# A change to a kernel

A Trainium2 kernel in Tile for eight cores. Each change is traced through the code before it is run; then its result is given, and at the end why.

## The inputs

From the reference program:

~~~python
kernel_name = 'mk_vit_tower_d1_tok_img512_r4_b47b0b'
~~~

The reference program's inputs, by name, type and shape, before any split over the cores:

~~~text
x: bfloat16 [128, 3, 224, 224]
L0_tok_W: bfloat16 [128, 2352]
L0_tok_b: bfloat16 [128]
L0_tok_class_token: bfloat16 [1, 128]
L0_tok_pos_embed: bfloat16 [65, 128]
L0_attn_proj_v_w: bfloat16 [256, 128]
L0_attn_proj_v_b: bfloat16 [256]
L0_attn_proj_mx_w: bfloat16 [640, 128]
L0_attn_proj_mx_b: bfloat16 [640]
L0_attn_proj_h_w: bfloat16 [128, 256]
L0_attn_proj_h_b: bfloat16 [128]
L0_attn_qk_weight: bfloat16 [2, 128]
L0_attn_qk_bias: bfloat16 [2, 128]
L0_attn_damping_factor: bfloat16 [128, 4, 1]
L0_attn_decay_factor: bfloat16 [128, 4, 1]
L0_attn_ema_expansion: bfloat16 [128, 4, 1]
L0_attn_ema_kernel_proj: bfloat16 [128, 4]
L0_attn_ema_residual_w: bfloat16 [128]
L0_attn_rel_pos_bias_w: bfloat16 [1023]
L0_attn_ln_w: bfloat16 [128]
L0_attn_ln_b: bfloat16 [128]
L0_ffn_Wr: bfloat16 [128, 8]
L0_ffn_W1: bfloat16 [8, 128, 512]
L0_ffn_b1: bfloat16 [8, 512]
L0_ffn_W2: bfloat16 [8, 512, 128]
L0_ffn_b2: bfloat16 [8, 128]
~~~

## The kernel

This version passes the check below.

~~~python
import concourse.bass as bass
import concourse.tile as tile
from concourse import mybir, masks, bass_isa
BF = mybir.dt.bfloat16
F32 = mybir.dt.float32
ALU = mybir.AluOpType
ACTF = mybir.ActivationFunctionType
AX = mybir.AxisListType
GROUPS = [list(range(8))]
LN_EPS = 1e-5
NTH = 7
ROUNDS = 8
def input_shard_spec():
    return {"x": (None, None, None, ("core_a", "core_b", "hbm"))}
def kernel(tc, ins, outs):
    nc = tc.nc
    out = outs[0]
    x = ins["x"]
    pid = nc.sync.partition_id()
    with (
        tc.sbuf_pool(name="const", bufs=1) as cp,
        tc.sbuf_pool(name="work", bufs=2) as wk,
        tc.sbuf_pool(name="hts", bufs=3) as hp,
        tc.psum_pool(name="ps", bufs=1) as pp,
    ):
        def ps_tp(shape, dt, name):
            return pp.tile(shape, dt, name=name, tag="tp", bufs=2)
        def ps_at(shape, dt, name):
            return pp.tile(shape, dt, name=name, tag="at", bufs=3)
        Wn = cp.tile([128, 2352], BF, name="Wn")
        nc.sync.dma_start(out=Wn[:], in_=ins["L0_tok_W"][:, :])
        xs = cp.tile([128, 8, 3, 784], BF, name="xs")
        xv = x.rearrange("i c (g p) w -> i c g (p w)", g=8)
        rows = cp.tile([45, 128], BF, name="rows")
        mxn = cp.tile([128, 5, 128], BF, name="mxn")
        wvn = cp.tile([128, 2, 128], BF, name="wvn")
        whn = cp.tile([128, 256], BF, name="whn")
        nc.scalar.dma_start(out=mxn[:], in_=ins["L0_attn_proj_mx_w"].rearrange("(k p) d -> p k d", p=128))
        nc.scalar.dma_start(out=wvn[:], in_=ins["L0_attn_proj_v_w"].rearrange("(k p) d -> p k d", p=128))
        nc.scalar.dma_start(out=whn[:], in_=ins["L0_attn_proj_h_w"][:, :])
        nc.scalar.dma_start(out=rows[0:5, :], in_=ins["L0_attn_proj_mx_b"].rearrange("(k d) -> k d", d=128))
        nc.scalar.dma_start(out=rows[5:37, :], in_=ins["L0_ffn_b1"].rearrange("e (k f) -> (e k) f", f=128))
        nc.scalar.dma_start(out=rows[37:39, :], in_=ins["L0_attn_qk_weight"][:, :])
        nc.scalar.dma_start(out=rows[39:41, :], in_=ins["L0_attn_qk_bias"][:, :])
        nc.scalar.dma_start(out=rows[41:42, :], in_=ins["L0_attn_ema_residual_w"].rearrange("(k d) -> k d", k=1))
        nc.scalar.dma_start(out=rows[42:43, :], in_=ins["L0_ffn_b1"][0:1, 0:128])
        nc.scalar.dma_start(out=rows[43:45, :], in_=ins["L0_attn_qk_weight"][:, :])
        ema = cp.tile([128, 4, 4], BF, name="ema")
        nc.scalar.dma_start(out=ema[:, 0, :], in_=ins["L0_attn_damping_factor"].rearrange("d h o -> d (h o)"))
        nc.scalar.dma_start(out=ema[:, 1, :], in_=ins["L0_attn_decay_factor"].rearrange("d h o -> d (h o)"))
        nc.scalar.dma_start(out=ema[:, 2, :], in_=ins["L0_attn_ema_expansion"].rearrange("d h o -> d (h o)"))
        nc.scalar.dma_start(out=ema[:, 3, :], in_=ins["L0_attn_ema_kernel_proj"][:, :])
        brow = cp.tile([1, 128 + 256 + 640 + 128], BF, name="brow")
        nc.scalar.dma_start(out=brow[:, 0:128], in_=ins["L0_tok_b"].rearrange("(k d) -> k d", k=1))
        nc.scalar.dma_start(out=brow[:, 128:384], in_=ins["L0_attn_proj_v_b"].rearrange("(k d) -> k d", k=1))
        nc.scalar.dma_start(out=brow[:, 384:1024], in_=ins["L0_attn_proj_mx_b"].rearrange("(k d) -> k d", k=1))
        nc.scalar.dma_start(out=brow[:, 1024:1152], in_=ins["L0_attn_proj_h_b"].rearrange("(k d) -> k d", k=1))
        clsb = cp.tile([128, 128], BF, name="clsb")
        nc.scalar.dma_start(out=clsb[:], in_=ins["L0_tok_class_token"][0:1, :].broadcast_to([128, 128]))
        posb = cp.tile([128, 9, 128], BF, name="posb")
        pe = ins["L0_tok_pos_embed"]
        nc.scalar.dma_start(out=posb[:, 8, :], in_=pe[0:1, :].broadcast_to([128, 128]))
        for g in range(8):
            nc.sync.dma_start(
                out=posb[:, g, :],
                in_=pe[bass.ds(pid + (1 + 8 * g), 1), :].broadcast_to([128, 128]),
            )
        lnwb = cp.tile([128, 128], BF, name="lnwb")
        lnbb = cp.tile([128, 128], BF, name="lnbb")
        nc.scalar.dma_start(out=lnwb[:], in_=ins["L0_attn_ln_w"].rearrange("(k d) -> k d", k=1).broadcast_to([128, 128]))
        nc.scalar.dma_start(out=lnbb[:], in_=ins["L0_attn_ln_b"].rearrange("(k d) -> k d", k=1).broadcast_to([128, 128]))
        relH = cp.tile([128, 128], BF, name="relH")
        rw_ = ins["L0_attn_rel_pos_bias_w"]
        rel_ap = rw_[384:384 + 255].copy() if False else rw_[384:512]
        rel_ap = bass.AP(tensor=rel_ap.tensor, offset=rel_ap.offset, ap=[[1, 128], [1, 128]])
        nc.scalar.dma_start(out=relH[:], in_=rel_ap)
        Wr = cp.tile([128, 8], BF, name="Wr")
        nc.scalar.dma_start(out=Wr[:], in_=ins["L0_ffn_Wr"][:, :])
        for g in range(8):
            nc.sync.dma_start(out=xs[:, g, :, :], in_=xv[:, :, g, :])
        W1 = cp.tile([128, 8, 512], BF, name="W1")
        W2 = cp.tile([128, 8, 4, 128], BF, name="W2")
        W1e = cp.tile([128, 512], BF, name="W1e")
        W2e = cp.tile([128, 4, 128], BF, name="W2e")
        b1e = cp.tile([4, 128], BF, name="b1e")
        b2e = cp.tile([1, 128], BF, name="b2e")
        Wre = cp.tile([128, 8], BF, name="Wre")
        nc.sync.dma_start(out=W1e[:], in_=ins["L0_ffn_W1"][bass.ds(pid, 1), :, :].rearrange("e d f -> d (e f)"))
        nc.sync.dma_start(out=W2e[:], in_=ins["L0_ffn_W2"][bass.ds(pid, 1), :, :].rearrange("e (k p) d -> p (e k) d", p=128))
        nc.sync.dma_start(out=b1e[:], in_=ins["L0_ffn_b1"][bass.ds(pid, 1), :].rearrange("e (k p) -> (e k) p", p=128))
        nc.sync.dma_start(out=b2e[:], in_=ins["L0_ffn_b2"][bass.ds(pid, 1), :])
        nc.sync.dma_start(out=Wre[:, 0:1], in_=ins["L0_ffn_Wr"][:, bass.ds(pid, 1)], allow_slow_non_contiguous=True)
        for e in range(8):
            nc.scalar.dma_start(out=W1[:, e, :], in_=ins["L0_ffn_W1"][e, :, :])
        for e in range(8):
            nc.scalar.dma_start(out=W2[:, e, :, :], in_=ins["L0_ffn_W2"][e, :, :].rearrange("(k p) d -> p k d", p=128))
        B2big = cp.tile([64, 8, 128], BF, name="B2big")
        nc.gpsimd.memset(B2big[:], 0.0)
        for t in range(8):
            nc.scalar.dma_start(out=B2big[8 * t:8 * t + 8, t, :], in_=ins["L0_ffn_b2"][:, :])
        ident = cp.tile([128, 128], BF, name="ident")
        masks.make_identity(nc, ident[:])
        antiI = cp.tile([128, 128], BF, name="antiI")
        nc.gpsimd.memset(antiI[:], 0.0)
        nc.gpsimd.affine_select(out=antiI[:], in_=antiI[:], compare_op=ALU.not_equal, fill=1.0,
                                base=-127, pattern=[[1, 128]], channel_multiplier=1)
        epsc = cp.tile([128, 1], F32, name="epsc")
        nc.vector.memset(epsc[:], LN_EPS)
        ones1 = cp.tile([1, 128], BF, name="ones1")
        nc.vector.memset(ones1[:], 1.0)
        identf = cp.tile([128, 128], F32, name="identf")
        masks.make_identity(nc, identf[:])
        WT = cp.tile([128, 19, 128], BF, name="WT")
        for k0, k1 in ((0, 7), (7, 13), (13, 19)):
            ps = ps_tp([128, k1 - k0, 128], BF, "pw")
            for k in range(k0, k1):
                w = min(128, 2352 - 128 * k)
                nc.tensor.transpose(ps[0:w, k - k0, :], Wn[:, 128 * k:128 * k + w], ident[:])
            if k1 == 19:
                nc.vector.tensor_copy(WT[:, k0:18, :], ps[:, 0:5, :])
                nc.vector.tensor_copy(WT[0:48, 18, :], ps[0:48, 5, :])
            else:
                nc.vector.tensor_copy(WT[:, k0:k1, :], ps[:])
        mxT = cp.tile([128, 5, 128], BF, name="mxT")
        ps = ps_tp([128, 5, 128], BF, "pw2")
        for k in range(5):
            nc.tensor.transpose(ps[:, k, :], mxn[:, k, :], ident[:])
        nc.vector.tensor_copy(mxT[:], ps[:])
        wvT = cp.tile([128, 2, 128], BF, name="wvT")
        whT = cp.tile([128, 2, 128], BF, name="whT")
        ps = ps_tp([128, 4, 128], BF, "pw3")
        for k in range(2):
            nc.tensor.transpose(ps[:, k, :], wvn[:, k, :], ident[:])
            nc.tensor.transpose(ps[:, 2 + k, :], whn[:, 128 * k:128 * k + 128], ident[:])
        nc.vector.tensor_copy(wvT[:], ps[:, 0:2, :])
        nc.vector.tensor_copy(whT[:], ps[:, 2:4, :])
        cols = cp.tile([128, 45], F32, name="cols")
        ps = ps_tp([128, 46], BF, "pw4")
        nc.tensor.transpose(ps[:, 0:45], rows[:], ident[0:45, 0:45])
        nc.vector.tensor_copy(cols[:], ps[:, 0:45])
        b1ec = cp.tile([128, 4], F32, name="b1ec")
        ps = ps_tp([128, 4], BF, "pw5")
        nc.tensor.transpose(ps[:], b1e[:], ident[0:4, 0:4])
        nc.vector.tensor_copy(b1ec[:], ps[:])
        qs = cp.tile([128, 2], F32, name="qs")
        nc.vector.tensor_scalar(qs[:, 0:1], cols[:, 37:38], 128 ** -0.5, None, ALU.mult)
        nc.vector.tensor_scalar(qs[:, 1:2], cols[:, 39:40], 128 ** -0.5, None, ALU.mult)
        bih = cp.tile([1, 128], F32, name="bih")
        nc.vector.tensor_tensor(bih[:], brow[:, 384 + 512:1024], brow[:, 1024:1152], ALU.add)
        bihb = cp.tile([1, 2, 128], BF, name="bihb")
        nc.vector.tensor_copy(bihb[:, 0, :], bih[:])
        nc.vector.tensor_tensor(bihb[:, 1, :], bih[:], bihb[:, 0, :], ALU.subtract)
        th = cp.tile([128, 2, 4], F32, name="th")
        nc.scalar.activation(th[:], ema[:, 0:2, :], ACTF.Exp, scale=-1.0)
        nc.vector.tensor_scalar(th[:], th[:], 1.0, None, ALU.add)
        nc.vector.reciprocal(th[:], th[:])
        qd = cp.tile([128, 4], F32, name="qd")
        nc.vector.tensor_tensor(qd[:], th[:, 0, :], th[:, 1, :], ALU.mult)
        nc.vector.tensor_scalar(qd[:], qd[:], -1.0, 1.0, ALU.mult, ALU.add)
        cd = cp.tile([128, 4], F32, name="cd")
        nc.vector.tensor_tensor(cd[:], ema[:, 2, :], ema[:, 3, :], ALU.mult)
        nc.vector.tensor_tensor(cd[:], cd[:], th[:, 0, :], ALU.mult)
        nc.vector.tensor_scalar(cd[:], cd[:], 0.5, None, ALU.mult)
        qt = cp.tile([128, 4, 2, 128], F32, name="qt")
        nc.gpsimd.memset(qt[:], 1.0)
        nc.gpsimd.memset(qt[:, :, :, 0:1], 0.0)
        for h in range(4):
            nc.vector.tensor_scalar(qt[:, h, :, :], qt[:, h, :, :], qd[:, h:h + 1], None, ALU.mult)
        Dg = cp.tile([128, 5, 128], BF, name="Dg")
        for h in range(4):
            nc.vector.tensor_scalar(Dg[:, h, :], identf[:], cd[:, h:h + 1], None, ALU.mult)
        nc.vector.tensor_scalar(Dg[:, 4, :], identf[:], cols[:, 41:42], None, ALU.mult)
        h2 = cp.tile([128, 9, 128], F32, name="h2")
        x2T = cp.tile([128, 9, 128], BF, name="x2T")
        lg = cp.tile([128, 8, 8], F32, name="lg")
        lgs = cp.tile([128, 8, 8], F32, name="lgs")
        lgc = cp.tile([128, 1], F32, name="lgc")
        def layer_norm(dst, src, ng, tag):
            st = wk.tile([128, ng, 6], F32, name="st" + tag)
            mv = wk.tile([128, ng, 2], F32, name="mv" + tag)
            rs = wk.tile([128, ng], F32, name="rs" + tag)
            for i in range(ng):
                nc.vector.bn_stats(st[:, i, :], src[:, i, :])
                nc.vector.bn_aggr(mv[:, i, :], st[:, i, :])
            nc.scalar.activation(rs[:], mv[:, :, 1], ACTF.Ln, bias=epsc[:])
            nc.scalar.activation(rs[:], rs[:], ACTF.Exp, scale=-0.5)
            for i in range(ng):
                nc.vector.tensor_scalar(dst[:, i, :], src[:, i, :], mv[:, i, 0:1], rs[:, i:i + 1],
                                        ALU.subtract, ALU.mult)
        def attention(plist):
            ng = len(plist)
            N = 128 * ng
            p0 = plist[0]
            s = f"_{ng}"
            h0 = wk.tile([128, ng, 128], F32, name="h0" + s)
            if p0 == 8:
                nc.vector.tensor_tensor(h0[:, 0, :], clsb[:], posb[:, 8, :], ALU.mult)
            else:
                po = ps_at([128, ng, 128], F32, "po")
                for i, g in enumerate(plist):
                    xT = wk.tile([128, 19, 128], BF, name="xTp")
                    flat = xs[:, g, :, :].rearrange("i c w -> i (c w)")
                    for j, (k0, k1) in enumerate(((0, 7), (7, 13), (13, 19))):
                        ps = ps_tp([128, k1 - k0, 128], BF, "px")
                        for k in range(k0, k1):
                            w = min(128, 2352 - 128 * k)
                            nc.tensor.transpose(ps[0:w, k - k0, :], flat[:, 128 * k:128 * k + w], ident[:])
                        if j == 2:
                            nc.scalar.copy(xT[:, k0:18, :], ps[:, 0:5, :])
                            nc.scalar.copy(xT[0:48, 18, :], ps[0:48, 5, :])
                        elif j == 1:
                            nc.scalar.copy(xT[:, k0:k1, :], ps[:])
                        else:
                            nc.vector.tensor_copy(xT[:, k0:k1, :], ps[:])
                    nc.tensor.matmul(po[:, i, :], ones1[:], brow[:, 0:128], start=True, stop=False)
                    for k in range(19):
                        w = min(128, 2352 - 128 * k)
                        nc.tensor.matmul(po[:, i, :], xT[0:w, k, :], WT[0:w, k, :], start=False, stop=k == 18)
                nc.vector.tensor_tensor(h0[:], po[:], posb[:, p0:p0 + ng, :], ALU.mult)
            xx = wk.tile([128, ng, 128], F32, name="xx" + s)
            layer_norm(xx, h0, ng, "a" + s)
            hb = wk.tile([128, ng, 128], F32, name="hb" + s)
            nc.gpsimd.tensor_tensor(hb[:], h0[:], lnbb[:].unsqueeze(1).broadcast_to([128, ng, 128]), ALU.add)
            xb = wk.tile([128, ng, 128], BF, name="xb" + s)
            nc.gpsimd.tensor_copy(xb[:], xx[:])
            pt = ps_at([128, ng, 128], BF, "pt")
            for i in range(ng):
                nc.tensor.transpose(pt[:, i, :], xb[:, i, :], ident[:])
            xTb = wk.tile([128, N], BF, name="xTb" + s)
            nc.scalar.copy(xTb[:], pt[:].rearrange("p g l -> p (g l)"))
            pe_ = ps_at([128, N], F32, "pema")
            for h in range(4):
                sc = wk.tile([128, N], BF, name="sc" + s, bufs=4)
                nc.vector.tensor_tensor_scan(sc[:], qt[:, h, 0:ng, :].rearrange("p g l -> p (g l)"), xTb[:], 0.0,
                                             ALU.mult, ALU.add)
                nc.tensor.matmul(pe_[:], Dg[:, h, :], sc[:], start=h == 0, stop=False)
            nc.tensor.matmul(pe_[:], Dg[:, 4, :], xTb[:], start=False, stop=True)
            emT = wk.tile([128, N], BF, name="emT" + s)
            nc.scalar.activation(emT[:], pe_[:], ACTF.Relu)
            V = wk.tile([128, ng, 256], BF, name="V" + s)
            pv = ps_at([128, ng, 256], F32, "pv")
            for i in range(ng):
                nc.tensor.matmul(pv[:, i, :], ones1[:], brow[:, 128:384], start=True, stop=False)
                nc.tensor.matmul(pv[:, i, :], xTb[:, 128 * i:128 * i + 128], wvT[:].rearrange("p k d -> p (k d)"),
                                 start=False, stop=True)
            nc.scalar.activation(V[:], pv[:], ACTF.Relu)
            pq = ps_at([128, N], F32, "pq")
            nc.tensor.matmul(pq[:], mxT[:, 1, :], emT[:], start=True, stop=True)
            qk = wk.tile([128, N], F32, name="qk" + s)
            nc.scalar.activation(qk[:], pq[:], ACTF.Relu, bias=cols[:, 1:2])
            qT = wk.tile([128, N], BF, name="qT" + s)
            kT = wk.tile([128, N], BF, name="kT" + s)
            nc.vector.tensor_scalar(qT[:], qk[:], qs[:, 0:1], qs[:, 1:2], ALU.mult, ALU.add)
            nc.vector.tensor_scalar(kT[:], qk[:], cols[:, 38:39], cols[:, 40:41], ALU.mult, ALU.add)
            psS = ps_at([128, ng, 128], F32, "psS")
            for i in range(ng):
                nc.tensor.matmul(psS[:, i, :], antiI[:], relH[:], start=True, stop=False)
                nc.tensor.matmul(psS[:, i, :], qT[:, 128 * i:128 * i + 128], kT[:, 128 * i:128 * i + 128],
                                 start=False, stop=True)
            nm = wk.tile([128, ng], F32, name="nm" + s)
            nc.vector.tensor_reduce(nm[:], psS[:], AX.X, ALU.max, negate=True)
            E = wk.tile([128, ng, 128], BF, name="E" + s)
            sm = wk.tile([128, ng], F32, name="sm" + s)
            for i in range(ng):
                nc.scalar.activation(E[:, i, :], psS[:, i, :], ACTF.Exp, bias=nm[:, i:i + 1], accum_out=sm[:, i:i + 1])
            nc.vector.reciprocal(sm[:], sm[:])
            for i in range(ng):
                nc.vector.tensor_scalar(E[:, i, :], E[:, i, :], sm[:, i:i + 1], None, ALU.mult)
            pa = ps_at([128, ng, 128], BF, "pa")
            for i in range(ng):
                nc.tensor.transpose(pa[:, i, :], E[:, i, :], ident[:])
            AT = wk.tile([128, ng, 128], BF, name="AT" + s)
            nc.vector.tensor_copy(AT[:], pa[:])
            pg = ps_at([128, 2, N], F32, "pg")
            gate = wk.tile([128, 2, N], BF, name="gate" + s)
            for c in range(2):
                nc.tensor.matmul(pg[:, c, :], mxT[:, 2 + c, :], emT[:], start=True, stop=True)
            for c in range(2):
                nc.scalar.activation(gate[:, c, :], pg[:, c, :], ACTF.Relu, bias=cols[:, 2 + c:3 + c])
            prw = ps_at([128, ng, 128], F32, "prw")
            for i in range(ng):
                nc.tensor.matmul(prw[:, i, :], ones1[:], brow[:, 384:512], start=True, stop=False)
                nc.tensor.matmul(prw[:, i, :], emT[:, 128 * i:128 * i + 128], mxT[:, 0, :], start=False, stop=True)
            tw = wk.tile([128, ng, 128], F32, name="tw" + s)
            nc.scalar.activation(tw[:], prw[:], ACTF.Exp, scale=-1.0)
            nc.gpsimd.tensor_scalar(tw[:], tw[:], 1.0, None, ALU.add)
            pw = ps_at([128, 2, N], F32, "pwo")
            for c in range(2):
                for i in range(ng):
                    nc.tensor.matmul(pw[:, c, 128 * i:128 * i + 128], V[:, i, 128 * c:128 * c + 128], AT[:, i, :],
                                     start=True, stop=True)
            wg = wk.tile([128, 2, N], BF, name="wg" + s)
            nc.vector.tensor_tensor(wg[:], pw[:], gate[:], ALU.mult)
            ph = ps_at([128, ng, 128], F32, "ph")
            for i in range(ng):
                sl = slice(128 * i, 128 * i + 128)
                nc.tensor.matmul(ph[:, i, :], ones1[:], bihb[:, 0, :], start=True, stop=False)
                nc.tensor.matmul(ph[:, i, :], ones1[:], bihb[:, 1, :], start=False, stop=False)
                nc.tensor.matmul(ph[:, i, :], emT[:, sl], mxT[:, 4, :], start=False, stop=False)
                for c in range(2):
                    nc.tensor.matmul(ph[:, i, :], wg[:, c, sl], whT[:, c, :], start=False, stop=c == 1)
            u = wk.tile([128, ng, 128], F32, name="u" + s)
            nc.vector.scalar_tensor_tensor(u[:], ph[:], 0.0, xx[:], ALU.max, ALU.subtract)
            nc.vector.reciprocal(tw[:], tw[:])
            nc.vector.tensor_tensor(u[:], u[:], tw[:], ALU.mult)
            nc.vector.tensor_tensor(u[:], u[:], xx[:], ALU.add)
            on = wk.tile([128, ng, 128], F32, name="on" + s)
            layer_norm(on, u, ng, "b" + s)
            nc.gpsimd.tensor_tensor(on[:], on[:], lnwb[:].unsqueeze(1).broadcast_to([128, ng, 128]), ALU.mult)
            nc.vector.tensor_tensor(h2[:, p0:p0 + ng, :], on[:], hb[:], ALU.add)
            x2 = wk.tile([128, ng, 128], F32, name="x2" + s)
            layer_norm(x2, h2[:, p0:p0 + ng, :], ng, "c" + s)
            xhl = wk.tile([128, 2, ng, 128], BF, name="xhl" + s)
            nc.gpsimd.tensor_copy(xhl[:, 0, :, :], x2[:])
            nc.gpsimd.tensor_tensor(xhl[:, 1, :, :], x2[:], xhl[:, 0, :, :], ALU.subtract)
            px2 = ps_at([128, 2, ng, 128], BF, "px2")
            for j in range(2):
                for i in range(ng):
                    nc.tensor.transpose(px2[:, j, i, :], xhl[:, j, i, :], ident[:])
            x2l = wk.tile([128, ng, 128], BF, name="x2l" + s)
            nc.scalar.copy(x2T[:, p0:p0 + ng, :], px2[:, 0, :, :])
            nc.vector.tensor_copy(x2l[:], px2[:, 1, :, :])
            rhs = Wre[:, 0:1] if p0 == 8 else Wr[:]
            pl = ps_at([128, ng, 8], F32, "pl")
            ncol = 1 if p0 == 8 else 8
            for i in range(ng):
                nc.tensor.matmul(pl[:, i, 0:ncol], x2T[:, p0 + i, :], rhs, start=True, stop=False)
                nc.tensor.matmul(pl[:, i, 0:ncol], x2l[:, i, :], rhs, start=False, stop=True)
            if p0 == 8:
                nc.vector.tensor_copy(lgc[:], pl[:, 0, 0:1])
            else:
                nc.vector.tensor_copy(lg[:, p0:p0 + ng, :], pl[:])
                nc.vector.tensor_copy(lgs[:, :, p0:p0 + ng], pl[:].rearrange("p g e -> p e g"))
        attention([8])
        for g in range(0, 8, 2):
            attention([g, g + 1])
        va = cp.tile([128, 66], F32, name="va")
        vg = va[:, 0:64].rearrange("p (r g) -> p r g", r=8)
        with tc.collective(replica_groups=GROUPS, shared_outs=[va[:, 0:64]], sems=1) as cc:
            (recv,) = cc.sems
            inc = cc.remote_dma_broadcast_einops(vg, lgs[:], remote_sem=recv, rearrange="R p S g -> S p R g")
            cc.wait_inc(recv, inc, acquire=[va[:, 0:64]])
        vv = cp.tile([128, 65], F32, name="vv")
        nc.vector.tensor_copy(vv[:, 0:64], va[:, 0:64])
        nc.vector.tensor_copy(vv[:, 64:65], lgc[:])
        mm = cp.tile([128, 2], F32, name="mm")
        nc.vector.tensor_reduce(mm[:, 0:1], vv[:], AX.X, ALU.max)
        nc.vector.tensor_reduce(mm[:, 1:2], vv[:], AX.X, ALU.min, negate=True)
        mg = cp.tile([128, 2], F32, name="mg")
        nc.gpsimd.partition_all_reduce(mg[:], mm[:], 128, bass_isa.ReduceOp.max)
        stt = cp.tile([128, 3], F32, name="stt")
        nc.vector.tensor_scalar(stt[:, 1:2], mg[:, 0:1], -1.0, None, ALU.mult)
        nc.vector.tensor_scalar(stt[:, 0:1], mg[:, 1:2], -1.0, None, ALU.mult)
        wid = cp.tile([128, ROUNDS], F32, name="wid")
        for r in range(ROUNDS):
            nc.vector.tensor_scalar(wid[:, r:r + 1], mg[:, 0:1], mg[:, 1:2], 8.0 ** -(r + 1), ALU.add, ALU.mult)
        io = cp.tile([128, NTH], F32, name="io")
        nc.gpsimd.iota(io[:], pattern=[[1, NTH]], base=1, channel_multiplier=0, allow_small_or_imprecise_dtypes=True)
        ez = cp.tile([128, 65], F32, name="ez")
        zz = cp.tile([128, 1], F32, name="zz")
        nc.scalar.activation(ez[:], vv[:], ACTF.Exp, bias=stt[:, 1:2], accum_out=zz[:])
        zg = cp.tile([128, 1], F32, name="zg")
        nc.gpsimd.partition_all_reduce(zg[:], zz[:], 128, bass_isa.ReduceOp.add)
        nc.vector.reciprocal(stt[:, 2:3], zg[:])
        junk = cp.tile([128, 65], BF, name="junk")
        for r in range(ROUNDS):
            thr = wk.tile([128, NTH], F32, name="thr")
            cnt = wk.tile([128, NTH], F32, name="cnt")
            cg = wk.tile([128, NTH], F32, name="cg")
            nc.vector.tensor_scalar(thr[:], io[:], wid[:, r:r + 1], stt[:, 0:1], ALU.mult, ALU.add)
            for k in range(NTH):
                nc.vector.tensor_scalar(junk[:], vv[:], thr[:, k:k + 1], 0.0, ALU.is_ge, ALU.add,
                                        accum_out=cnt[:, k:k + 1])
            nc.gpsimd.partition_all_reduce(cg[:], cnt[:], 128, bass_isa.ReduceOp.add)
            sj = wk.tile([128, NTH], F32, name="sj")
            sn = wk.tile([128, 1], F32, name="sn")
            nc.vector.tensor_scalar(sj[:], cg[:], 1023.5, 0.0, ALU.is_ge, ALU.add, accum_out=sn[:])
            nc.vector.scalar_tensor_tensor(stt[:, 0:1], sn[:], wid[:, r:r + 1], stt[:, 0:1], ALU.mult, ALU.add)
        sta = cp.tile([128, 8, 3], F32, name="sta")
        with tc.collective(replica_groups=GROUPS, shared_outs=[sta[:]], sems=1) as cc:
            (recv,) = cc.sems
            inc = cc.remote_dma_broadcast_einops(sta[:], stt[:], remote_sem=recv, repeat="R p f -> S p R f")
            cc.wait_inc(recv, inc, acquire=[sta[:]])
        wt = cp.tile([128, 8, 8], F32, name="wt")
        mk = cp.tile([128, 8, 8], F32, name="mk")
        def stb(k):
            return sta[:, :, k].unsqueeze(1).broadcast_to([128, 8, 8])
        nc.vector.tensor_tensor(mk[:], lg[:], stb(0), ALU.is_ge)
        nc.vector.tensor_tensor(mk[:], mk[:], stb(2), ALU.mult)
        nc.vector.tensor_tensor(wt[:], lg[:], stb(1), ALU.add)
        nc.scalar.activation(wt[:], wt[:], ACTF.Exp)
        nc.vector.tensor_tensor(wt[:], wt[:], mk[:], ALU.mult)
        wb = cp.tile([128, 64], BF, name="wb")
        nc.vector.tensor_copy(wb[:], wt[:].rearrange("p g e -> p (g e)"))
        pwt = ps_tp([64, 128], BF, "pwt")
        nc.tensor.transpose(pwt[:], wb[:], ident[:])
        wT = cp.tile([64, 128], BF, name="wT")
        nc.vector.tensor_copy(wT[:], pwt[:])
        acc = cp.tile([128, 8, 128], F32, name="acc")
        for a in range(2):
            pb = ps_at([128, 4, 128], F32, "pb")
            for t in range(4):
                nc.tensor.matmul(pb[:, t, :], wT[:], B2big[:, 4 * a + t, :], start=True, stop=True)
            nc.vector.tensor_tensor(acc[:, 4 * a:4 * a + 4, :], pb[:], h2[:, 4 * a:4 * a + 4, :], ALU.add)
        def mlp(xin, w1, b1col, w2, n, name):
            hT = hp.tile([128, 4, n], BF, name="hT" + name)
            for f in range(4):
                pm = pp.tile([128, n], F32, name="pm", tag="m1", bufs=2)
                nc.tensor.matmul(pm[:], w1[:, 128 * f:128 * f + 128], xin, start=True, stop=True)
                nc.scalar.activation(hT[:, f, :], pm[:], ACTF.Gelu, bias=b1col(f))
            return hT
        hT = mlp(x2T[:, 8, :], W1e, lambda f: b1ec[:, f:f + 1], W2e, 128, "c")
        pc = pp.tile([128, 128], F32, name="pc", tag="m2", bufs=1)
        nc.tensor.matmul(pc[:], ones1[:], b2e[:], start=True, stop=False)
        for f in range(4):
            nc.tensor.matmul(pc[:], hT[:, f, :], W2e[:, f, :], start=False, stop=f == 3)
        yc = cp.tile([128, 128], F32, name="yc")
        nc.vector.tensor_copy(yc[:], pc[:])
        for a in range(2):
            xin = x2T[:, 4 * a:4 * a + 4, :].rearrange("p g l -> p (g l)")
            oraw = []
            for e in range(8):
                hT = mlp(xin, W1[:, e, :], lambda f: cols[:, 5 + 4 * e + f:6 + 4 * e + f], None, 512, "g")
                po = pp.tile([128, 4, 128], F32, name="po2", tag="m2", bufs=1)
                for t in range(4):
                    for f in range(4):
                        nc.tensor.matmul(po[:, t, :], hT[:, f, 128 * t:128 * t + 128], W2[:, e, f, :],
                                         start=f == 0, stop=f == 3)
                if a == 0:
                    o = cp.tile([128, 4, 128], BF, name=f"oraw{e}")
                    nc.vector.tensor_copy(o[:], po[:])
                else:
                    o = po
                oraw.append(o)
                if a == 1:
                    for t in range(4):
                        nc.vector.scalar_tensor_tensor(acc[:, 4 + t, :], po[:, t, :], wt[:, 4 + t, e:e + 1],
                                                       acc[:, 4 + t, :], ALU.mult, ALU.add)
            mine = cp.tile([128, 4, 128], BF, name=f"mine{a}")
            if a == 0:
                for e in range(8):
                    for t in range(4):
                        nc.vector.scalar_tensor_tensor(acc[:, t, :], oraw[e][:, t, :], wt[:, t, e:e + 1],
                                                       acc[:, t, :], ALU.mult, ALU.add)
                wc = cp.tile([128, 2], F32, name="wc")
                nc.vector.tensor_scalar(wc[:, 0:1], lgc[:], stt[:, 0:1], stt[:, 2:3], ALU.is_ge, ALU.mult)
                nc.vector.tensor_tensor(wc[:, 1:2], wc[:, 0:1], ez[:, 64:65], ALU.mult)
                ycb = cp.tile([128, 128], F32, name="ycb")
                nc.vector.tensor_scalar(ycb[:], yc[:], wc[:, 1:2], None, ALU.mult)
                yall = cp.tile([128, 8, 128], F32, name="yall")
                with tc.collective(replica_groups=GROUPS, shared_outs=[yall[:]], sems=1) as cc:
                    (recv,) = cc.sems
                    inc = cc.remote_dma_broadcast_einops(yall[:], ycb[:], remote_sem=recv, repeat="R p f -> S p R f")
                    cc.wait_inc(recv, inc, acquire=[yall[:]])
                ysum = cp.tile([128, 128], F32, name="ysum")
                nc.vector.tensor_reduce(ysum[:], yall[:].rearrange("p r d -> p d r"), AX.X, ALU.add)
                oc = cp.tile([128, 128], BF, name="oc")
                nc.vector.tensor_tensor(oc[:], ysum[:], h2[:, 8, :], ALU.add)
                nc.sync.dma_start(out=out[:, 0, :], in_=oc[:])
            nc.vector.tensor_copy(mine[:], acc[:, 4 * a:4 * a + 4, :])
            G = cp.tile([128, 4, 8, 128], BF, name=f"G{a}")
            with tc.collective(replica_groups=GROUPS, shared_outs=[G[:]], sems=1) as cc:
                (recv,) = cc.sems
                inc = cc.remote_dma_broadcast_einops(G[:], mine[:], remote_sem=recv, repeat="R p g f -> S p g R f")
                cc.wait_inc(recv, inc, acquire=[G[:]])
            nc.sync.dma_start(
                out=out[:, 1 + 32 * a:33 + 32 * a, :],
                in_=G[:].rearrange("p g r f -> p (g r) f"),
            )
~~~

## The check

Each version is built for the chip and then run in the instruction-level simulator with its race detector on. The run must end, and the outputs must be finite and agree with the reference within bounds. A version can fail by a data race, a semaphore race, a deadlock, NaN or inf, wrong values, a read of memory that it has not written, or a refusal by the build. The simulator fills memory that was never written with NaN and refuses most reads of bytes that still belong to an earlier tile. Tile gives a tile its slot at its first write; tiles of one tag take their slots in the order in which the code first writes them, while other ready work may be reordered; a deadlock over slots is found when the kernel is built.

## Change 1, to the kernel above

~~~diff
--- before.py
+++ after.py
@@ -27,57 +27,23 @@
             return pp.tile(shape, dt, name=name, tag="tp", bufs=2)
         def ps_at(shape, dt, name):
             return pp.tile(shape, dt, name=name, tag="at", bufs=3)
+        def row1(ap):
+            return ap.rearrange("(k d) -> k d", k=1)
         Wn = cp.tile([128, 2352], BF, name="Wn")
-        nc.sync.dma_start(out=Wn[:], in_=ins["L0_tok_W"][:, :])
         xs = cp.tile([128, 8, 3, 784], BF, name="xs")
         xv = x.rearrange("i c (g p) w -> i c g (p w)", g=8)
-        rows = cp.tile([45, 128], BF, name="rows")
         mxn = cp.tile([128, 5, 128], BF, name="mxn")
         wvn = cp.tile([128, 2, 128], BF, name="wvn")
         whn = cp.tile([128, 256], BF, name="whn")
-        nc.scalar.dma_start(out=mxn[:], in_=ins["L0_attn_proj_mx_w"].rearrange("(k p) d -> p k d", p=128))
-        nc.scalar.dma_start(out=wvn[:], in_=ins["L0_attn_proj_v_w"].rearrange("(k p) d -> p k d", p=128))
-        nc.scalar.dma_start(out=whn[:], in_=ins["L0_attn_proj_h_w"][:, :])
-        nc.scalar.dma_start(out=rows[0:5, :], in_=ins["L0_attn_proj_mx_b"].rearrange("(k d) -> k d", d=128))
-        nc.scalar.dma_start(out=rows[5:37, :], in_=ins["L0_ffn_b1"].rearrange("e (k f) -> (e k) f", f=128))
-        nc.scalar.dma_start(out=rows[37:39, :], in_=ins["L0_attn_qk_weight"][:, :])
-        nc.scalar.dma_start(out=rows[39:41, :], in_=ins["L0_attn_qk_bias"][:, :])
-        nc.scalar.dma_start(out=rows[41:42, :], in_=ins["L0_attn_ema_residual_w"].rearrange("(k d) -> k d", k=1))
-        nc.scalar.dma_start(out=rows[42:43, :], in_=ins["L0_ffn_b1"][0:1, 0:128])
-        nc.scalar.dma_start(out=rows[43:45, :], in_=ins["L0_attn_qk_weight"][:, :])
+        rows = cp.tile([42, 128], BF, name="rows")
         ema = cp.tile([128, 4, 4], BF, name="ema")
-        nc.scalar.dma_start(out=ema[:, 0, :], in_=ins["L0_attn_damping_factor"].rearrange("d h o -> d (h o)"))
-        nc.scalar.dma_start(out=ema[:, 1, :], in_=ins["L0_attn_decay_factor"].rearrange("d h o -> d (h o)"))
-        nc.scalar.dma_start(out=ema[:, 2, :], in_=ins["L0_attn_ema_expansion"].rearrange("d h o -> d (h o)"))
-        nc.scalar.dma_start(out=ema[:, 3, :], in_=ins["L0_attn_ema_kernel_proj"][:, :])
         brow = cp.tile([1, 128 + 256 + 640 + 128], BF, name="brow")
-        nc.scalar.dma_start(out=brow[:, 0:128], in_=ins["L0_tok_b"].rearrange("(k d) -> k d", k=1))
-        nc.scalar.dma_start(out=brow[:, 128:384], in_=ins["L0_attn_proj_v_b"].rearrange("(k d) -> k d", k=1))
-        nc.scalar.dma_start(out=brow[:, 384:1024], in_=ins["L0_attn_proj_mx_b"].rearrange("(k d) -> k d", k=1))
-        nc.scalar.dma_start(out=brow[:, 1024:1152], in_=ins["L0_attn_proj_h_b"].rearrange("(k d) -> k d", k=1))
         clsb = cp.tile([128, 128], BF, name="clsb")
-        nc.scalar.dma_start(out=clsb[:], in_=ins["L0_tok_class_token"][0:1, :].broadcast_to([128, 128]))
         posb = cp.tile([128, 9, 128], BF, name="posb")
-        pe = ins["L0_tok_pos_embed"]
-        nc.scalar.dma_start(out=posb[:, 8, :], in_=pe[0:1, :].broadcast_to([128, 128]))
-        for g in range(8):
-            nc.sync.dma_start(
-                out=posb[:, g, :],
-                in_=pe[bass.ds(pid + (1 + 8 * g), 1), :].broadcast_to([128, 128]),
-            )
         lnwb = cp.tile([128, 128], BF, name="lnwb")
         lnbb = cp.tile([128, 128], BF, name="lnbb")
-        nc.scalar.dma_start(out=lnwb[:], in_=ins["L0_attn_ln_w"].rearrange("(k d) -> k d", k=1).broadcast_to([128, 128]))
-        nc.scalar.dma_start(out=lnbb[:], in_=ins["L0_attn_ln_b"].rearrange("(k d) -> k d", k=1).broadcast_to([128, 128]))
         relH = cp.tile([128, 128], BF, name="relH")
-        rw_ = ins["L0_attn_rel_pos_bias_w"]
-        rel_ap = rw_[384:384 + 255].copy() if False else rw_[384:512]
-        rel_ap = bass.AP(tensor=rel_ap.tensor, offset=rel_ap.offset, ap=[[1, 128], [1, 128]])
-        nc.scalar.dma_start(out=relH[:], in_=rel_ap)
         Wr = cp.tile([128, 8], BF, name="Wr")
-        nc.scalar.dma_start(out=Wr[:], in_=ins["L0_ffn_Wr"][:, :])
-        for g in range(8):
-            nc.sync.dma_start(out=xs[:, g, :, :], in_=xv[:, :, g, :])
         W1 = cp.tile([128, 8, 512], BF, name="W1")
         W2 = cp.tile([128, 8, 4, 128], BF, name="W2")
         W1e = cp.tile([128, 512], BF, name="W1e")
@@ -85,31 +51,61 @@
         b1e = cp.tile([4, 128], BF, name="b1e")
         b2e = cp.tile([1, 128], BF, name="b2e")
         Wre = cp.tile([128, 8], BF, name="Wre")
-        nc.sync.dma_start(out=W1e[:], in_=ins["L0_ffn_W1"][bass.ds(pid, 1), :, :].rearrange("e d f -> d (e f)"))
-        nc.sync.dma_start(out=W2e[:], in_=ins["L0_ffn_W2"][bass.ds(pid, 1), :, :].rearrange("e (k p) d -> p (e k) d", p=128))
-        nc.sync.dma_start(out=b1e[:], in_=ins["L0_ffn_b1"][bass.ds(pid, 1), :].rearrange("e (k p) -> (e k) p", p=128))
-        nc.sync.dma_start(out=b2e[:], in_=ins["L0_ffn_b2"][bass.ds(pid, 1), :])
-        nc.sync.dma_start(out=Wre[:, 0:1], in_=ins["L0_ffn_Wr"][:, bass.ds(pid, 1)], allow_slow_non_contiguous=True)
-        for e in range(8):
-            nc.scalar.dma_start(out=W1[:, e, :], in_=ins["L0_ffn_W1"][e, :, :])
-        for e in range(8):
-            nc.scalar.dma_start(out=W2[:, e, :, :], in_=ins["L0_ffn_W2"][e, :, :].rearrange("(k p) d -> p k d", p=128))
         B2big = cp.tile([64, 8, 128], BF, name="B2big")
-        nc.gpsimd.memset(B2big[:], 0.0)
-        for t in range(8):
-            nc.scalar.dma_start(out=B2big[8 * t:8 * t + 8, t, :], in_=ins["L0_ffn_b2"][:, :])
+        pe = ins["L0_tok_pos_embed"]
+        nc.sync.dma_start(out=Wn[:], in_=ins["L0_tok_W"][:, :])
+        nc.scalar.dma_start(out=mxn[:], in_=ins["L0_attn_proj_mx_w"].rearrange("(k p) d -> p k d", p=128))
+        nc.scalar.dma_start(out=clsb[:], in_=ins["L0_tok_class_token"][0:1, :].broadcast_to([128, 128]))
+        nc.scalar.dma_start(out=posb[:, 8, :], in_=pe[0:1, :].broadcast_to([128, 128]))
+        nc.scalar.dma_start(out=wvn[:], in_=ins["L0_attn_proj_v_w"].rearrange("(k p) d -> p k d", p=128))
+        nc.scalar.dma_start(out=whn[:], in_=ins["L0_attn_proj_h_w"][:, :])
+        nc.sync.dma_start(out=xs[:, 0, :, :], in_=xv[:, :, 0, :])
+        nc.scalar.dma_start(out=relH[:], in_=bass.AP(tensor=ins["L0_attn_rel_pos_bias_w"][384:512].tensor, offset=384,
+                                                     ap=[[1, 128], [1, 128]]))
+        for g in range(1, 8):
+            nc.sync.dma_start(out=xs[:, g, :, :], in_=xv[:, :, g, :])
+        nc.sync.dma_start(out=W1[:], in_=ins["L0_ffn_W1"].rearrange("e d f -> d e f"))
+        for a in range(2):
+            nc.sync.dma_start(out=W2[:, 4 * a:4 * a + 4, :, :],
+                              in_=ins["L0_ffn_W2"][4 * a:4 * a + 4].rearrange("e (k p) d -> p (e k) d", p=128))
+        for k, nm_ in enumerate(("damping_factor", "decay_factor", "ema_expansion")):
+            nc.gpsimd.dma_start(out=ema[:, k, :], in_=ins["L0_attn_" + nm_].rearrange("d h o -> d (h o)"))
+        nc.gpsimd.dma_start(out=ema[:, 3, :], in_=ins["L0_attn_ema_kernel_proj"][:, :])
+        nc.gpsimd.dma_start(out=rows[41:42, :], in_=row1(ins["L0_attn_ema_residual_w"]))
+        nc.gpsimd.dma_start(out=rows[0:5, :], in_=ins["L0_attn_proj_mx_b"].rearrange("(k d) -> k d", d=128))
+        nc.gpsimd.dma_start(out=rows[37:39, :], in_=ins["L0_attn_qk_weight"][:, :])
+        nc.gpsimd.dma_start(out=rows[39:41, :], in_=ins["L0_attn_qk_bias"][:, :])
+        nc.gpsimd.dma_start(out=rows[5:37, :], in_=ins["L0_ffn_b1"].rearrange("e (k f) -> (e k) f", f=128))
+        nc.gpsimd.dma_start(out=brow[:, 0:128], in_=row1(ins["L0_tok_b"]))
+        nc.gpsimd.dma_start(out=brow[:, 128:384], in_=row1(ins["L0_attn_proj_v_b"]))
+        nc.gpsimd.dma_start(out=brow[:, 384:1024], in_=row1(ins["L0_attn_proj_mx_b"]))
+        nc.gpsimd.dma_start(out=brow[:, 1024:1152], in_=row1(ins["L0_attn_proj_h_b"]))
+        nc.gpsimd.dma_start(out=lnbb[:], in_=row1(ins["L0_attn_ln_b"]).broadcast_to([128, 128]))
+        nc.gpsimd.dma_start(out=lnwb[:], in_=row1(ins["L0_attn_ln_w"]).broadcast_to([128, 128]))
+        pid = nc.gpsimd.partition_id()
+        nc.gpsimd.dma_start(
+            out=posb[:, 0:8, :],
+            in_=pe[1:65, :].rearrange("(g r) d -> r g d", r=8)[bass.ds(pid, 1), :, :].broadcast_to([128, 8, 128]),
+        )
+        nc.gpsimd.dma_start(out=Wr[:], in_=ins["L0_ffn_Wr"][:, :])
+        nc.gpsimd.dma_start(out=Wre[:, 0:1], in_=ins["L0_ffn_Wr"][:, bass.ds(pid, 1)], allow_slow_non_contiguous=True)
+        nc.gpsimd.dma_start(out=b1e[:], in_=ins["L0_ffn_b1"][bass.ds(pid, 1), :].rearrange("e (k p) -> (e k) p", p=128))
+        nc.gpsimd.dma_start(out=b2e[:], in_=ins["L0_ffn_b2"][bass.ds(pid, 1), :])
+        nc.gpsimd.dma_start(out=W1e[:], in_=ins["L0_ffn_W1"][bass.ds(pid, 1), :, :].rearrange("e d f -> d (e f)"))
+        nc.gpsimd.dma_start(out=W2e[:], in_=ins["L0_ffn_W2"][bass.ds(pid, 1), :, :].rearrange("e (k p) d -> p (e k) d", p=128))
         ident = cp.tile([128, 128], BF, name="ident")
         masks.make_identity(nc, ident[:])
         antiI = cp.tile([128, 128], BF, name="antiI")
         nc.gpsimd.memset(antiI[:], 0.0)
         nc.gpsimd.affine_select(out=antiI[:], in_=antiI[:], compare_op=ALU.not_equal, fill=1.0,
                                 base=-127, pattern=[[1, 128]], channel_multiplier=1)
-        epsc = cp.tile([128, 1], F32, name="epsc")
-        nc.vector.memset(epsc[:], LN_EPS)
         ones1 = cp.tile([1, 128], BF, name="ones1")
         nc.vector.memset(ones1[:], 1.0)
         identf = cp.tile([128, 128], F32, name="identf")
         masks.make_identity(nc, identf[:])
+        nc.gpsimd.memset(B2big[:], 0.0)
+        for t in range(8):
+            nc.sync.dma_start(out=B2big[8 * t:8 * t + 8, t, :], in_=ins["L0_ffn_b2"][:, :])
         WT = cp.tile([128, 19, 128], BF, name="WT")
         for k0, k1 in ((0, 7), (7, 13), (13, 19)):
             ps = ps_tp([128, k1 - k0, 128], BF, "pw")
@@ -134,10 +130,10 @@
             nc.tensor.transpose(ps[:, 2 + k, :], whn[:, 128 * k:128 * k + 128], ident[:])
         nc.vector.tensor_copy(wvT[:], ps[:, 0:2, :])
         nc.vector.tensor_copy(whT[:], ps[:, 2:4, :])
-        cols = cp.tile([128, 45], F32, name="cols")
-        ps = ps_tp([128, 46], BF, "pw4")
-        nc.tensor.transpose(ps[:, 0:45], rows[:], ident[0:45, 0:45])
-        nc.vector.tensor_copy(cols[:], ps[:, 0:45])
+        cols = cp.tile([128, 42], F32, name="cols")
+        ps = ps_tp([128, 42], BF, "pw4")
+        nc.tensor.transpose(ps[:], rows[:], ident[0:42, 0:42])
+        nc.vector.tensor_copy(cols[:], ps[:])
         b1ec = cp.tile([128, 4], F32, name="b1ec")
         ps = ps_tp([128, 4], BF, "pw5")
         nc.tensor.transpose(ps[:], b1e[:], ident[0:4, 0:4])
@@ -151,9 +147,8 @@
         nc.vector.tensor_copy(bihb[:, 0, :], bih[:])
         nc.vector.tensor_tensor(bihb[:, 1, :], bih[:], bihb[:, 0, :], ALU.subtract)
         th = cp.tile([128, 2, 4], F32, name="th")
-        nc.scalar.activation(th[:], ema[:, 0:2, :], ACTF.Exp, scale=-1.0)
-        nc.vector.tensor_scalar(th[:], th[:], 1.0, None, ALU.add)
-        nc.vector.reciprocal(th[:], th[:])
+        nc.scalar.activation(th[:], ema[:, 0:2, :], ACTF.Tanh, scale=0.5)
+        nc.vector.tensor_scalar(th[:], th[:], 0.5, 0.5, ALU.mult, ALU.add)
         qd = cp.tile([128, 4], F32, name="qd")
         nc.vector.tensor_tensor(qd[:], th[:, 0, :], th[:, 1, :], ALU.mult)
         nc.vector.tensor_scalar(qd[:], qd[:], -1.0, 1.0, ALU.mult, ALU.add)
@@ -182,8 +177,7 @@
             for i in range(ng):
                 nc.vector.bn_stats(st[:, i, :], src[:, i, :])
                 nc.vector.bn_aggr(mv[:, i, :], st[:, i, :])
-            nc.scalar.activation(rs[:], mv[:, :, 1], ACTF.Ln, bias=epsc[:])
-            nc.scalar.activation(rs[:], rs[:], ACTF.Exp, scale=-0.5)
+            nc.gpsimd.tensor_scalar(rs[:], mv[:, :, 1], LN_EPS, -0.5, ALU.add, ALU.pow)
             for i in range(ng):
                 nc.vector.tensor_scalar(dst[:, i, :], src[:, i, :], mv[:, i, 0:1], rs[:, i:i + 1],
                                         ALU.subtract, ALU.mult)
@@ -282,8 +276,7 @@
                 nc.tensor.matmul(prw[:, i, :], ones1[:], brow[:, 384:512], start=True, stop=False)
                 nc.tensor.matmul(prw[:, i, :], emT[:, 128 * i:128 * i + 128], mxT[:, 0, :], start=False, stop=True)
             tw = wk.tile([128, ng, 128], F32, name="tw" + s)
-            nc.scalar.activation(tw[:], prw[:], ACTF.Exp, scale=-1.0)
-            nc.gpsimd.tensor_scalar(tw[:], tw[:], 1.0, None, ALU.add)
+            nc.scalar.activation(tw[:], prw[:], ACTF.Tanh, scale=0.5)
             pw = ps_at([128, 2, N], F32, "pwo")
             for c in range(2):
                 for i in range(ng):
@@ -301,9 +294,8 @@
                     nc.tensor.matmul(ph[:, i, :], wg[:, c, sl], whT[:, c, :], start=False, stop=c == 1)
             u = wk.tile([128, ng, 128], F32, name="u" + s)
             nc.vector.scalar_tensor_tensor(u[:], ph[:], 0.0, xx[:], ALU.max, ALU.subtract)
-            nc.vector.reciprocal(tw[:], tw[:])
-            nc.vector.tensor_tensor(u[:], u[:], tw[:], ALU.mult)
-            nc.vector.tensor_tensor(u[:], u[:], xx[:], ALU.add)
+            nc.vector.scalar_tensor_tensor(u[:], tw[:], 1.0, u[:], ALU.add, ALU.mult)
+            nc.vector.scalar_tensor_tensor(u[:], u[:], 0.5, xx[:], ALU.mult, ALU.add)
             on = wk.tile([128, ng, 128], F32, name="on" + s)
             layer_norm(on, u, ng, "b" + s)
             nc.gpsimd.tensor_tensor(on[:], on[:], lnwb[:].unsqueeze(1).broadcast_to([128, ng, 128]), ALU.mult)
@@ -318,7 +310,7 @@
                 for i in range(ng):
                     nc.tensor.transpose(px2[:, j, i, :], xhl[:, j, i, :], ident[:])
             x2l = wk.tile([128, ng, 128], BF, name="x2l" + s)
-            nc.scalar.copy(x2T[:, p0:p0 + ng, :], px2[:, 0, :, :])
+            last_act.append(nc.scalar.copy(x2T[:, p0:p0 + ng, :], px2[:, 0, :, :]))
             nc.vector.tensor_copy(x2l[:], px2[:, 1, :, :])
             rhs = Wre[:, 0:1] if p0 == 8 else Wr[:]
             pl = ps_at([128, ng, 8], F32, "pl")
@@ -331,6 +323,7 @@
             else:
                 nc.vector.tensor_copy(lg[:, p0:p0 + ng, :], pl[:])
                 nc.vector.tensor_copy(lgs[:, :, p0:p0 + ng], pl[:].rearrange("p g e -> p e g"))
+        last_act = []
         attention([8])
         for g in range(0, 8, 2):
             attention([g, g + 1])
@@ -407,7 +400,8 @@
             for f in range(4):
                 pm = pp.tile([128, n], F32, name="pm", tag="m1", bufs=2)
                 nc.tensor.matmul(pm[:], w1[:, 128 * f:128 * f + 128], xin, start=True, stop=True)
-                nc.scalar.activation(hT[:, f, :], pm[:], ACTF.Gelu, bias=b1col(f))
+                with tc.issue_after(last_act[-1]):
+                    nc.scalar.activation(hT[:, f, :], pm[:], ACTF.Gelu, bias=b1col(f))
             return hT
         hT = mlp(x2T[:, 8, :], W1e, lambda f: b1ec[:, f:f + 1], W2e, 128, "c")
         pc = pp.tile([128, 128], F32, name="pc", tag="m2", bufs=1)
~~~

### Trace

1. Hunks in order. (a) Helper `row1`; all input DMAs regrouped, with the small loads moved from the scalar queue to the gpsimd queue. `rows` shrinks from 45 to 42 partitions. `posb[:, 0:8, :]` becomes one DMA, `W1` one, `W2` two. `pid` is read again on gpsimd, and `relH` has a literal offset. (b) `epsc` is removed; the `B2big` memset and its eight loads move down, the loads to the sync queue. (c) `cols` and the "pw4" PSUM tile (tag tp) become 42 wide. (d) `th` uses Tanh. (e) `layer_norm` makes `rs` by one gpsimd `pow`. (f) `tw` holds Tanh of `prw`, with no gpsimd add. (g) The `u` arithmetic becomes two fused instructions. (h) `last_act` collects the scalar copies into `x2T`. (i) Gelus are wrapped in `tc.issue_after(last_act[-1])`.

2. Is every row of `rows` written before the transpose reads it? The writes are `rows[41:42]`, `rows[0:5]`, `rows[37:39]`, `rows[39:41]`, `rows[5:37]`. Together they cover 0 to 41 with no gap. The removed rows 42 to 44 held duplicates. Readers of `cols` use 1, 2, 3, 37, 38, 39, 40, 41, and `5 + 4 * e + f`, which is 5 at e=0 f=0, 21 at e=4 f=0 and 36 at e=7 f=3. All lie below 42. The transpose has input [42,128], identity `ident[0:42, 0:42]` and output [128,42] in bf16: 84 bytes with an even count, so the paired half-word writes of a 2-byte transpose cover whole words. Covered.

3. Does the merged `posb` load fetch the same rows? Formerly, group g took row `pid + (1 + 8 * g)`. Now `pe[1:65, :].rearrange("(g r) d -> r g d", r=8)` gives element [r, g] = row 1 + 8g + r, and `bass.ds(pid, 1)` picks r = pid. For pid=3: g=0 gives 4, g=4 gives 36, g=7 gives 60, matching the old 4, 36, 60. The shape [1,8,128] broadcasts to [128,8,128], equal to the destination. Only the source repeats, which the Trainium skill's DMA page permits; destination elements are named once. `posb[:, 8, :]` is still loaded on the scalar queue.

4. Which engine's `pid` do the dynamic DMAs use? `pid = nc.sync.partition_id()` remains at the top, but no sync DMA uses it now. `pid = nc.gpsimd.partition_id()` stands before the first `bass.ds(pid, ...)`, and each of the six dynamic transfers is `nc.gpsimd.dma_start`. Register and issuer agree.

5. Do the weight merges agree in shape and order? `W1[:]` is [128,8,512] and "e d f -> d e f" gives [128,8,512]. For `W2`, the destination `W2[:, 4 * a:4 * a + 4, :, :]` is [128,4,4,128], while "e (k p) d -> p (e k) d" gives [128,16,128]. The ranks differ, although both hold 2048 elements per partition in the same order: index 4e + k against [e, k]. Grouping e and k is a legal single stride, since e steps 512 rows and k steps 128, four times less. The destination is contiguous at 4096 bytes per partition, so flat order places expert 4a+e, chunk k correctly. Does the builder accept unequal ranks with equal counts? No printed line settles it, and the Trainium skill does not say. This stays a residual risk without evidence of refusal.

6. Are the moved loads within what a gpsimd DMA can do? No transposing flag, cast or accumulate appears, and tiles and inputs are treated as bf16 as before. `posb` gives 128 × 8 runs of 256 bytes and `W2e` 128 × 4 runs. `Wre[:, 0:1]` has 2-byte runs and keeps `allow_slow_non_contiguous=True`. Only column 0 of `Wre` is read, by `Wre[:, 0:1]`. `lnbb` and `lnwb` broadcast a [1,128] view.

7. Does `relH` read in bounds? Offset 384 with steps 1 and 1 ends at 384 + 127 + 127 = 638. The old code used the slice's own offset at 384; the same addresses result if the tensor starts at 0, as an input of its own does.

8. `B2big`: `nc.gpsimd.memset(B2big[:], 0.0)` precedes the eight sync DMAs into `B2big[8 * t:8 * t + 8, t, :]` in trace order. They overlap the memset's bytes, so the tracked write-after-write dependency produces a wait. The reader in the `pb` loop comes far later. Removing `epsc` leaves no reader: its sole use was the deleted Ln bias.

9. Is the `th` identity right? sigmoid(x) = 0.5·tanh(x/2) + 0.5. `ACTF.Tanh, scale=0.5` followed by `0.5, 0.5, ALU.mult, ALU.add` is exactly that. `qd` and `cd` consume sigmoid values as before, and `ema[:, 0:2, :]` is written by two gpsimd DMAs.

10. `nc.gpsimd.tensor_scalar(rs[:], mv[:, :, 1], LN_EPS, -0.5, ALU.add, ALU.pow)` computes (var + 1e-5)^-0.5, the old exp(-0.5·ln(...)). Operands: `mv` and `rs` are `wk` tiles in SBUF, so the rule that GpSimd cannot touch PSUM is met. Shapes are [128,ng] against [128,ng] with step 2. Var is non-negative, so the base is positive and no NaN arises. Every `bn_aggr` on vector precedes it; `rs` is then read by vector as a pointer scalar, both cross-engine and tracked. Whether Pool takes `pow` the Trainium skill does not say; the operator is an elementwise one on fp32.

11. `tw` and `u`. Old: u = (relu(ph) − xx)·sigmoid + xx. New: `tw` = tanh(prw/2); u = (tw + 1)·u, then u = 0.5·u + xx. With tanh = 0.2, sigmoid = 0.6, and (1.2·d)·0.5 = 0.6·d: equal. The second inputs `u` and `xx` are SBUF tiles starting at partition 0, as is `tw`. In-place output at identical addresses is elementwise. No PSUM operand is doubled. `prw` is read by one scalar instruction, so the release of its "at" slot keeps its old place.

12. Can the `issue_after` edge close a cycle? `last_act = []` stands before `attention([8])`, and five calls append five copies. At the first `mlp` call `last_act[-1]` is the copy for `attention([6, 7])`. Gelus are traced later on the same scalar engine, and that copy depends on attention work only, none of it on "m1", "m2" or `hts` slots. Early `pm` matmuls may fill both "m1" slots and then pause, but attention uses "tp" and "at". Can a paused mlp matmul block attention on the in-order tensor queue? A third `pm` needs a Gelu, which needs the copy; the scheduler assigns a slot only when released, so such a matmul is not placed ahead of work the release depends on. No cycle.

13. Precision: the top-1024 threshold rests on logits from `x2`. A direct power replaces two table evaluations, and Tanh is a 4-ULP fit against 400 for Exp in the ScalarE page, so drift is not enlarged.

14. Weighing: arithmetic, coverage and ordering close. The open points are both builder acceptance, namely the [128,4,4,128] against [128,16,128] DMA and `pow` on gpsimd. The riskiest new access is the merged `W2` load; the matching flat order 4e + k, with 2048 elements on each side, is what closes its data placement. A pass is forecast, with a build refusal as the chief alternative.

Verdict before the run: it passes the check (chance of passing: 73 in 100).

### Result

The version was refused by the build.

~~~text
AssertionError: tensor_scalar on nc.gpsimd: op0=add and op1=pow must each be one of bypass, add, subtract, mult, max, min, is_equal, is_gt, is_ge, is_le, is_lt, the Pool engine's TENSOR_SCALAR op set (neuron-cc: NCC_IXCG966 "Instruction engine check failed (Pool)"; a bit-vector op pair is a Vector-engine-only form there, NCC_IBIR766). not_equal and the bit-vector ops run on nc.vector.tensor_scalar; divide, pow, mod and abs_max on neither engine's tensor_scalar
~~~

## Trying a fix

The message lists the operators that the Pool engine's `tensor_scalar` takes. `add` is among them; `pow` is not, and it runs on neither engine's `tensor_scalar`, so `nc.vector` would be refused too. The change set this off in `layer_norm`, whose line has op0 `ALU.add` and op1 `ALU.pow`; steps 10 and 14 left its acceptance open. A repair must supply (var + 1e-5)^-0.5 from accepted operations. The Ln and Exp pair of the passing version does, and its bias `epsc` must return with it. No other printed line uses `pow`. A second fault likely lies behind: `last_act` keeps what `nc.scalar.copy` returns, a builder's wrapper, while `tc.issue_after` needs the instruction inside, which has the name that its edge records. The wrapper's `ins` supplies that and keeps the ordering.

~~~diff
--- before.py
+++ after.py
@@ -100,4 +100,6 @@
         nc.gpsimd.affine_select(out=antiI[:], in_=antiI[:], compare_op=ALU.not_equal, fill=1.0,
                                 base=-127, pattern=[[1, 128]], channel_multiplier=1)
+        epsc = cp.tile([128, 1], F32, name="epsc")
+        nc.vector.memset(epsc[:], LN_EPS)
         ones1 = cp.tile([1, 128], BF, name="ones1")
         nc.vector.memset(ones1[:], 1.0)
@@ -178,5 +180,6 @@
                 nc.vector.bn_stats(st[:, i, :], src[:, i, :])
                 nc.vector.bn_aggr(mv[:, i, :], st[:, i, :])
-            nc.gpsimd.tensor_scalar(rs[:], mv[:, :, 1], LN_EPS, -0.5, ALU.add, ALU.pow)
+            nc.scalar.activation(rs[:], mv[:, :, 1], ACTF.Ln, bias=epsc[:])
+            nc.scalar.activation(rs[:], rs[:], ACTF.Exp, scale=-0.5)
             for i in range(ng):
                 nc.vector.tensor_scalar(dst[:, i, :], src[:, i, :], mv[:, i, 0:1], rs[:, i:i + 1],
@@ -401,5 +404,5 @@
                 pm = pp.tile([128, n], F32, name="pm", tag="m1", bufs=2)
                 nc.tensor.matmul(pm[:], w1[:, 128 * f:128 * f + 128], xin, start=True, stop=True)
-                with tc.issue_after(last_act[-1]):
+                with tc.issue_after(last_act[-1].ins):
                     nc.scalar.activation(hT[:, f, :], pm[:], ACTF.Gelu, bias=b1col(f))
             return hT
~~~

`rs` is computed as in the passing version, and `epsc` adds one small tile, which that version also held. The input DMAs are written before the refused line, so their construction got past it. The new risk is the attribute `ins`, which no printed line shows. After it come the scheduler's handling of the Gelu edges and the Tanh forms, both sound on the page. A pass is likelier than not. Chance of passing: 77 in 100.

The patched version passed the check.

The run confirms that the build accepts the patched version and that its outputs agree; it was not run on a chip. The patch cures the refusal. It gives up one part of the change: `rs` comes again from a Ln and an Exp on the scalar engine, with `epsc` restored. No run tested the `.ins` hunk alone, so neither its need nor the try's account of a wrapper and a name is proven.

## Why change 1 failed

The rule that decides the case comes from the message: both operators of a Pool `tensor_scalar` must belong to the builder's set, whatever the values and shapes. Before the change these lines were protected because the only operator that the kernel gave a Pool `tensor_scalar` was `ALU.add`, and the root came from the scalar engine's Ln and Exp. The first call to reach the refused line is `layer_norm(xx, h0, ng, "a" + s)` within `attention([8])`.

On a chip. The build refuses this version, so no program exists and nothing reaches a chip.

The trace in hindsight. Step 10 went wrong. It checked memory space, shapes and the sign of the base, then left open whether Pool takes `pow` and leaned on "the operator is an elementwise one on fp32." Being elementwise does not make an operator legal for this instruction form on this engine. The kernel before the change used Pool `tensor_scalar` only with `ALU.add`, and `pow` appears nowhere in it. That marks the operator as unproven; the refusal itself follows from the builder's operator set.

Step 14 named `pow` as open, yet made the `W2` load the riskiest access. That load is unchanged in the patched version, so the rank doubt of step 5 was no fault.

Step 1 is loose: the loads indexed by `pid` came to gpsimd from the sync queue, not from the scalar queue.

Step 12 weighed only the order that the `tc.issue_after` edge imposes. It took for granted that the value returned by `nc.scalar.copy` is what the call accepts. The patched version passes `last_act[-1].ins` instead, and no printed run shows whether the old argument would have been refused.

To carry over. When a change moves arithmetic into a new instruction form, check each ALU operator against the set allowed for that form on that engine. For `pow` with a constant exponent, the message rules out `tensor_scalar` on both engines, while the scalar engine's Ln and Exp pair passed.
